# A change to a kernel

A Trainium2 kernel in raw Bass. Each change is traced through the code before it is run; then its result is given, and at the end why.

## The inputs

From the reference program:

~~~python
kernel_name = 'mk_hybrid_d1_jaxref_r8_3c020f'
~~~

The reference program's inputs, by name, type and shape:

~~~text
L0_attn_a_hidden_states: float32 [4, 512, 128]
L0_attn_a_rms1_w: float32 [128]
L0_attn_a_rms2_w: float32 [128]
L0_attn_a_in_proj_w: float32 [128, 512]
L0_attn_a_conv_w: float32 [256, 1, 4]
L0_attn_a_conv_b: float32 [256]
L0_attn_a_x_proj_w: float32 [256, 96]
L0_attn_a_dt_proj_w: float32 [64, 256]
L0_attn_a_dt_proj_b: float32 [256]
L0_attn_a_A_log: float32 [256, 16]
L0_attn_a_D_skip: float32 [256]
L0_attn_a_out_proj_w: float32 [256, 128]
L0_attn_a_router_w: float32 [128, 8]
L0_attn_a_Wg: float32 [8, 128, 512]
L0_attn_a_Wu: float32 [8, 128, 512]
L0_attn_a_Wd: float32 [8, 512, 128]
L0_attn_b_W_dq: float32 [64, 128]
L0_attn_b_W_uq: float32 [128, 64]
L0_attn_b_W_dkv: float32 [64, 128]
L0_attn_b_W_uk: float32 [128, 64]
L0_attn_b_W_uv: float32 [128, 64]
L0_attn_b_W_o: float32 [128, 128]
L0_ffn_w_gate: int32 [384, 128]
L0_ffn_w_up: int32 [384, 128]
L0_ffn_w_down: int32 [128, 384]
~~~

## The kernel

This version passes the check below. Parts that the changes do not touch are left out, as marked.

~~~python
from contextlib import ExitStack
import concourse.bass as bass
from concourse import mybir
F32 = mybir.dt.float32
BF16 = mybir.dt.bfloat16
F32R = mybir.dt.float32r
I32 = mybir.dt.int32
U32 = mybir.dt.uint32
ALU = mybir.AluOpType
ACT = mybir.ActivationFunctionType
AX = mybir.AxisListType.X
P = 128
EPS = 1e-5
NEG = -1.0e38
class Chain:
    def __init__(self, eng, sem):
        self.eng, self.sem, self.n = eng, sem, 0
    def link(self, ins):
        self.n += 1
        ins.then_inc(self.sem, 1)
        self.eng.wait_ge(self.sem, self.n)
def build(nc, x_in, rms1_w, rms2_w, in_proj_w, conv_w, conv_b, x_proj_w, dt_proj_w, dt_proj_b,
          A_log, D_skip, out_proj_w, router_w, Wg, Wu, Wd, W_dq, W_uq, W_dkv, W_uk, W_uv, W_o,
          w_gate, w_up, w_down, out):
    NB, L, D = x_in.shape
    NT = NB * L // P
    TB = L // P
    DI = in_proj_w.shape[1] // 2
    CT = DI // P
    NS = A_log.shape[1]
    DC = conv_w.shape[2]
    RK = dt_proj_w.shape[0]
    NE, _, FF = Wg.shape
    FT = FF // P
    HID = w_gate.shape[0]
    HT = HID // P
    QL, KVL = W_dq.shape[0], W_dkv.shape[0]
    NH, HS = 16, D // 16
    HG = 4
    HB = 2
    HL = HB * L
    QS = float(HS) ** -0.5
    DQ = 1.0 / 127.0
# ... lines 44 to 47 left out
    with ctx:
        def sb(name, shape, dt=F32):
            return ctx.enter_context(nc.sbuf_tensor(name, shape, dt))
        def sem(name):
            return ctx.enter_context(nc.semaphore(name))
        ps = ctx.enter_context(nc.psum_tensor("ps", [P, 8, 512], F32))
        def bank(k, n=1):
            return ps[:, k, :] if n == 1 else ps[:, k:k + n, :]
# ... lines 56 to 62 left out
        ident = sb("ident", [P, P])
# ... lines 64 to 80 left out
        ARENA = 32 * 1024
        arena = sb("arena", [P, ARENA])
        at = [0]
        LATE = 4 * CT * HL
        with nc.sbuf_tensor("late", [P, LATE], F32) as late:
# ... lines 86 to 89 left out
        x_lo = sb("x_lo", [P, NB, L], F32R)
        def late_carve(first, shape):
            n = 1
            for d in shape:
                n *= d
            names = " ".join(f"a{i}" for i in range(len(shape)))
            return late[:, first:first + n].rearrange(f"p ({names}) -> p {names}",
                                                      **{f"a{i}": d for i, d in enumerate(shape)})
        def carve(shape, dt=F32):
            n = 1
            for s in shape:
                n *= s
            words = n if dt != BF16 else n // 2
            a = arena[:, at[0]:at[0] + words]
            at[0] += words
            assert at[0] <= ARENA, at[0]
            if dt != F32:
                a = a.bitcast(dt)
            names = " ".join(f"a{i}" for i in range(len(shape)))
            if len(shape) == 1:
                return a
            return a.rearrange(f"p ({names}) -> p {names}", **{f"a{i}": s for i, s in enumerate(shape)})
# ... lines 112 to 130 left out
        dx = carve([CT, HL])
        dts = carve([HB, L])
        bc3 = carve([HL], BF16)
        scan_from = at[0]
        v = carve([HB, CT, L])
        u = carve([HB, CT, L])
        bcr = carve([HB, L])
        bcp = carve([HB, 2, L], BF16)
        v_to = at[0]
        at[0] = scan_from
        RING = 4
        dBx = late_carve(0, [RING, HL])
        hst = carve([2, HL])
        hC = carve([RING, HL])
        at[0] = max(at[0], v_to)
        wint = carve([3, HID], I32)
        wflt = carve([3, HID])
        adq, auq, adkv, auk, auv, ao = (carve([P]) for _ in range(6))
        auqT, aoT, aqqT, akT, av = (carve([P]) for _ in range(5))
        bs = carve([2, HL])
        at[0] = scan_from
        rmax = carve([NT, 8])
        ridx = carve([NT, 8], U32)
        req = carve([2, NT, NE])
        at[0] = moe_from
        sg = carve([2, L])
        hh = carve([2, FT, L])
        moe_to = at[0]
        at[0] = 0
        QR = 7 * HS
        MR = QR + 3
        SL = 3
# ... lines 163 to 217 left out
        s_pad = sem("attn_padding_ready")
        s_rs = sem("reciprocal_sum_ready")
        s_u = sem("softplus_log_ready")
        s_dl = sem("delta_ready")
        s_dx = sem("dx_ready")
        s_bps = sem("b_broadcast_done")
        s_cps = sem("c_broadcast_done")
        s_bs = sem("b_copied")
        s_da = sem("dA_ready")
        s_dbx = sem("dBx_ready")
        s_scan = sem("scan_done")
        s_hc = sem("hC_ready")
        s_ys = sem("y_summed")
        s_yg = sem("y_gated")
        s_op = sem("out_proj_done")
        s_r = sem("residual_ready")
        s_h2 = sem("h2_ready")
        s_tr2 = sem("h2_transposed")
        s_h2T = sem("h2T_ready")
        s_rt = sem("router_done")
        s_rx = sem("router_logits_copied")
        s_rs2 = sem("router_shifted")
        s_re = sem("router_exp")
        s_wt = sem("router_weights_ready")
        s_mw = [sem(f"expert_loaded{k}") for k in range(2)]
# ... lines 243 to 284 left out
        block = ctx.enter_context(nc.Block())
        def wait(eng, s, n):
            if not isinstance(n, int) or n > 0:
                eng.wait_ge(s, n)
        def tiles(b):
            return slice(TB * b, TB * b + TB)
        max_rows = bank(7).bitcast(BF16)[0:6 * (NH // 4), 0:L]
        def ffn_input(p, b):
            return (xT[:, 0, :], xT[:, 1, :], xE[:, 0:L], xT[:, 0, :])[b] if p else h2T[:, b, :]
        def o_bank(b, qt):
            return 6 if b == NB - 1 and qt % 2 else 7
        def tiles_of(h):
            return slice(2 * TB * h, 2 * TB * h + 2 * TB)
        def state_of(h, e, n):
            return (h * CT + e) * NS + n
        def mamba_in(h, c):
            return h2T[:, HB + c, :] if h else xT[:, c, :]
        loads = [(w1c[:, :], rms1_w.rearrange("(p o) -> p o", o=1)),
                 (w2c[:, :], rms2_w.rearrange("(p o) -> p o", o=1)),
                 (ipw[:, :], in_proj_w), (dtw[0:RK, :], dt_proj_w), (rw[:, :], router_w),
                 (convw[:, :, :], conv_w.rearrange("(e p) o k -> p e (o k)", p=P)),
                 (aneg[:, :, :], A_log.rearrange("(e p) n -> p e n", p=P)),
                 (opw[:, :, :], out_proj_w.rearrange("(e p) d -> p e d", p=P))]
        loads += [(dst[:, e:e + 1], src[e * P:e * P + P].rearrange("(p o) -> p o", o=1))
                  for e in range(CT) for dst, src in ((convb, conv_b), (dtb, dt_proj_b), (dsk, D_skip))]
        loads.append((xpw[:, :, :], x_proj_w.rearrange("(e p) n -> p e n", p=P)))
        def turn(rows, cols=P):
            turn.n += 1
            return ps[0:rows, (turn.n - 1) % 4, 0:cols]
        turn.n = 0
        prep = []
        for src, dst in ((0, wgT), (1, wuT), (2, None)):
# ... lines 317 to 329 left out
        NPREP = len(prep)
        turns = (((0, 0, 0), (0, 2, P)), ((1, 0, 0), (1, 2, P)), ((0, 1, 0), (1, 1, 2 * P)), ((0, 3, 0),), ((1, 3, 0),))
        TURNS = len(turns)
        PAIRS, UNITS, LAG = NH // 2, (NH // 4) * TB, 2
        HP = PAIRS // 2
        uses = {"qk": "qk_rest", "o_turn": "o_add"}
        PATTERN = (("maxima", 0, "use", "maxima", 1, "maxima", "values", "short"),
# ... lines 337 to 377 left out
        last = NB - 1
# ... lines 379 to 381 left out
        before = [[("f_turn", 0, 2), ("f_norm", 0, 3)], [("o_turn", last, 0), ("o_turn", last, 1)] + later]
# ... lines 383 to 391 left out
        def attend(parts, events):
            for name, *args in events:
                if name in parts:
                    parts[name](*args)
        @block.sync
        def _(sp):
# ... lines 398 to 400 left out
            for b in range(NB):
                sp.dma_start(x[:, tiles(b), :], xd[b]).then_inc(s_x[b], 16)
            sp.wait_ge(s_w, 16 * len(loads))
            for dst, src in (
                (wint[:, 0, :].rearrange("p (t d) -> p t d", t=HT), w_gate.rearrange("(t p) d -> p t d", p=P)),
# ... lines 406 to 409 left out
            ):
                sp.dma_start(dst, src).then_inc(s_aw, 16)
            with sp.Fori(0, NE // 2) as pair:
                e0 = pair * 2
# ... lines 414 to 427 left out
            def place_zeros(b):
                for r in range(2):
                    sp.dma_start(qq[64 * r + QR:64 * r + 64, b % SL, :, :],
                                 zeror[0:64 - QR, :].unsqueeze(1).to_broadcast([64 - QR, PAIRS, L])
                                 ).then_inc(s_qz[b], 16)
            def place(b, w, parts):
                g = b % SL
                for n, part in enumerate(((0, 0, 1, 0, 2, 1, 1), (0, 1, 0, 2, 0, 1, 2))[w]):
                    if part in parts:
                        for r in range(2):
                            rows = slice(64 * r + HS * n, 64 * r + HS * n + HS)
                            sp.dma_start(kz[rows, g, r, :, :] if w else qq[rows, g, :, :],
                                         qp[64 * r:64 * r + 64, w, part, :]).then_inc(s_qk[b][w], 16)
            def place_first(b, w):
                if b >= SL:
                    sp.wait_ge(s_s2, 2 * UNITS * (b - SL + 1))
                if w == 0 and b:
                    place_zeros(b)
                sp.wait_ge(s_qh, 2 * b + w + 1)
                place(b, w, (0,))
            def place_rest(b, w):
                sp.wait_ge(s_qp, 2 * (2 * b + w) + 2)
                place(b, w, (1, 2))
# ... lines 451 to 457 left out
        def _(pool):
            G = nc.gpsimd
# ... lines 460 to 478 left out
            def powers(col, width):
                asked[0] += 1
                pool.wait_ge(s_var, asked[0])
                G.tensor_tensor(small[:, 2, col:col + width], small[:, 1, col:col + width],
                                neghalf[:, col:col + width], ALU.pow).then_inc(s_rstd, 1)
            for h in range(HB):
                powers(2 * TB * h, 2 * TB)
                powers(2 * TB * h, 2 * TB)
            pool.wait_ge(s_aw, 16 * 9)
            G.tensor_copy(wflt[:, :, :], wint[:, :, :]).then_inc(s_wflt, 1)
            for h in range(HB):
                pool.wait_ge(s_dl, HB * h + 1)
                G.tensor_tensor(dx[:, :, 0:L], delta[:, :, 0:L], xc[:, :, 0:L], ALU.mult).then_inc(s_dx, 1)
                pool.wait_ge(s_dx, HB * h + HB)
                for e in range(CT):
                    for n in range(NS):
                        g = state_of(h, e, n)
                        pool.wait_ge(s_bs, g + 1)
                        wait(pool, s_scan, HB * (g - RING + 1))
                        G.tensor_tensor(dBx[:, g % RING, :], dx[:, e, :], bs[:, g % 2, :],
                                        ALU.mult).then_inc(s_dbx, 1)
                powers(2 * TB * h, 2 * TB)
            pool.wait_ge(s_op, NB)
            pool.wait_ge(s_wpc, NPREP)
            pool.wait_ge(s_wt, 1)
            ch.link(G.memset(vv[:, :, :, :, :].rearrange("p b t h w -> p (b t h) w"), 0.0))
            G.memset(vv[:, :, :, :, :].rearrange("p b t h w -> p (b t h) w")[:, :, HS:HS + 1],
                     1.0).then_inc(s_pad, 1)
            G.memset(onesr[:, :], 1.0)
            G.memset(zeror[:, :], 0.0).then_inc(s_pad, 1)
            G.memset(kz[:, :, :, :, :].rearrange("p g r j l -> p (g r j l)").bitcast(F32), 0.0).then_inc(s_pad, 1)
            def norm(b):
                powers(TB * b, TB)
            def add_output(b, qt):
                pool.wait_ge(s_yn, b * TB + qt + 1)
                G.tensor_tensor(x[:, TB * b + qt, :], x[:, TB * b + qt, :], yn[:, qt, :], ALU.add).then_inc(s_ya, 1)
            def split_qk(b, w):
                n = 2 * b + w
                pool.wait_ge(s_qr, n + 1)
                if b:
                    pool.wait_ge(s_qk[b - 1][w], 16 * 14)
                G.tensor_copy(qp[:, w, 1, :], qr[:, w, :]).then_inc(s_qp, 1)
                pool.wait_ge(s_qp, 2 * n + 1)
                G.tensor_tensor(qp[:, w, 2, :], qr[:, w, :], qp[:, w, 1, :], ALU.subtract).then_inc(s_qp, 1)
            def split_max(b, q):
                k, n = b % 2, 2 * b + q
                pool.wait_ge(s_mx, (2 * b + q + 1) * HP * TURNS)
                wait(pool, s_mt, n - 3)
                js = slice(HP * q, HP * q + HP)
                src, rest = nm[:, k, :, :, js], nr[:, k, :, :, js]
                first, second, third = (m3[:, k, q, :, :, c, :] for c in range(3))
                ch.link(G.tensor_copy(first, src))
                ch.link(G.tensor_tensor(rest, src, first, ALU.subtract))
                ch.link(G.tensor_copy(second, rest))
                G.tensor_tensor(third, rest, second, ALU.subtract).then_inc(s_m3, 1)
# ... lines 534 to 536 left out
        def _(act):
            S = nc.scalar
            ch = Chain(act, s_ach)
            for dst, src in loads:
                act.dma_start(dst, src).then_inc(s_w, 16)
            S.preload_act_table(ACT.Exp)
            act.wait_ge(s_w, 16 * len(loads))
            S.activation(aneg[:, :, :], aneg[:, :, :], ACT.Exp).then_inc(s_aexp, 1)
            def mamba_input(h, c, k):
                act.wait_ge(s_tr, HB * h + c + 1)
                S.activation(mamba_in(h, c), bank(k), ACT.Copy, scale=w1c[:, 0:1]).then_inc(s_xT, 1)
            for c in range(HB):
                mamba_input(0, c, c)
            def moe_input(h):
                for c in range(HB):
                    b = HB * h + c
                    act.wait_ge(s_tr2, b + 1)
                    S.activation(h2T[:, b, :], bank(4 + c), ACT.Copy, scale=w2c[:, 0:1]).then_inc(s_h2T, 1)
            def logits(h):
                act.wait_ge(s_rt, h + 1)
                S.copy(wtok[:, tiles_of(h), :],
                       ps[:, 7 * h, 0:2 * TB * NE].rearrange("p (t e) -> p t e", e=NE)).then_inc(s_rx, 1)
            for h in range(HB):
                if h:
                    act.wait_ge(s_op, HB * h)
                for c in range(HB):
                    b = HB * h + c
                    banks = ((2, 3, 4, 5), (6, 7, 0, 1))[c]
                    for e in range(CT):
                        act.wait_ge(s_ip, 4 * b + e + 1)
                        S.copy(xip[:, c, e, 4:4 + L], bank(banks[e])).then_inc(s_xi, 1)
                    for e in range(CT):
                        act.wait_ge(s_ip, 4 * b + 2 + e + 1)
# ... lines 570 to 584 left out
                for c in range(HB):
                    b = HB * h + c
                    act.wait_ge(s_pj, b + 1)
                    S.copy(dts[0:RK, c, :], ps[0:RK, (4, 0)[c], :]).then_inc(s_dts, 1)
                S.preload_act_table_set("natural_log_exp_and_others")
                for c in range(HB):
                    b = HB * h + c
                    act.wait_ge(s_v, b + 1)
                    ch.link(S.activation(u[:, c, :, :], u[:, c, :, :], ACT.Exp))
                    S.activation(u[:, c, :, :], u[:, c, :, :], ACT.Ln, bias=1.0).then_inc(s_u, 1)
                def copy_b(g):
                    act.wait_ge(s_bps, g + 1)
                    wait(act, s_dbx, g - 1)
                    S.copy(bs[:, g % 2, :].rearrange("p (c l) -> p c l", c=HB), bank(4, 2)).then_inc(s_bs, 1)
                def decay(g, e, n, c):
                    wait(act, s_scan, HB * (g - 1) + c + 1)
                    act.wait_ge(s_dl, HB * h + c + 1)
                    S.activation(bank(6 + c), delta[:, e, c * L:c * L + L], ACT.Exp,
                                 scale=aneg[:, e, n:n + 1]).then_inc(s_da, 1)
                first = state_of(h, 0, 0)
                copy_b(first)
                copy_b(first + 1)
                for e in range(CT):
                    for n in range(NS):
                        g = state_of(h, e, n)
                        decay(g, e, n, 0)
                        if g + 2 < first + CT * NS:
                            copy_b(g + 2)
                        decay(g, e, n, 1)
            for n, (src, _, _, _, dst, _) in enumerate(prep):
                act.wait_ge(s_wp, n + 1)
                if n in (NPREP - 2, NPREP - 6):
                    S.activation(dst.rearrange("p (r d j) -> p j r d", r=2, d=HS),
                                 src.rearrange("p (j r d) -> p j r d", r=2, d=HS), ACT.Copy,
                                 scale=QS if n == NPREP - 2 else 1.0).then_inc(s_wpc, 1)
                else:
                    S.copy(dst, src).then_inc(s_wpc, 1)
            moe_input(HB - 1)
            logits(HB - 1)
            act.wait_ge(s_rs2, 1)
            S.activation(wtok[:, :, :], wtok[:, :, :], ACT.Exp).then_inc(s_re, 1)
            S.preload_act_table(ACT.Silu)
            def turn(b):
                act.wait_ge(s_at, b + 1)
                wait(act, s_av, b)
                S.copy(xA[:, 0:L], bank(7)).then_inc(s_axT, 1)
            def first_part(b, w):
                act.wait_ge(s_aq, 2 * b + w + 1)
                if b:
                    act.wait_ge(s_qk[b - 1][w], 16 * 14)
                S.copy(qp[:, w, 0, :], bank(7)).then_inc(s_qh, 1)
            def vals(b):
                act.wait_ge(s_av, b + 1)
                act.wait_ge(s_pad, 3)
                S.copy(vv[:, b, :, :, 0:HS], bank(7).rearrange("p (t h d) -> p t h d", t=TB, d=HS)).then_inc(s_vv, 1)
            def place_max(b, q):
                n = 2 * b + q
                act.wait_ge(s_mt, n + 1)
                if b:
                    act.wait_ge(s_mp[b - 1][q], 32)
                S.copy(mrow[0:6 * HP, q, :], max_rows).then_inc(s_mr, 1)
                act.wait_ge(s_mr, n + 1)
                for r in range(2):
                    act.dma_start(qq[64 * r + QR:64 * r + MR, b % SL, HP * q:HP * q + HP, :],
                                  mrow[3 * HP * r:3 * HP * (r + 1), q, :]).then_inc(s_mp[b][q], 16)
            def exps(c, q):
                kt = c % TB
                if q == 0:
                    wait(act, s_pv, c - 1)
                act.wait_ge(s_s2, 2 * c + q + 1)
                S.activation(pt[:, c % 2, 2 * q:2 * q + 2, kt * P:L], ps[:, 2 * q:2 * q + 2, kt * P:L],
                             ACT.Exp).then_inc(s_ex, 1)
            def outputs(c):
                if c % TB == TB - 1:
                    b, n = c // UNITS, c // TB
                    act.wait_ge(s_pv, c + 1)
                    wait(act, s_ott, b * TB)
                    S.copy(ot[:, n % 4, :], bank(6)).then_inc(s_ot, 1)
            def f_turn(p, b):
                act.wait_ge(s_ft, p * NB + b + 1)
                S.copy(ffn_input(p, b), bank(6 + p)).then_inc(s_fxT, 1)
            parts = dict(f_turn=f_turn, turn=turn, qk=first_part, vals=vals, place_max=place_max, scores=exps, values=outputs)
            def experts(e0, more):
                for j in range(2 * NB):
                    for f in range(FT):
                        m = e0 * (NB * FT) + (j * FT + f)
                        act.wait_ge(s_g, m + 1)
                        act.wait_ge(s_hm, m + 1)
                        S.activation(sg[:, f % 2, :], bank(f % 2), ACT.Silu).then_inc(s_sg, 1)
                        if not more and (j, f) in in_moe:
                            attend(parts, in_moe[j, f])
# ... lines 676 to 678 left out
            def ffn(p):
                attend(parts, before[p])
                for b in range(NB):
                    for f in range(HT):
                        m = (p * NB + b) * HT + f
                        act.wait_ge(s_fg, m + 1)
                        wait(act, s_fh, m - 1)
                        S.activation(fsg[:, m % 2, :], bank(m % 2), ACT.Silu, scale=DQ).then_inc(s_fs, 1)
                        attend(parts, in_ffn[p].get((b, f), []))
# ... lines 688 to 693 left out
        def _(dve):
            V = nc.vector
            ch = Chain(dve, s_dch)
            count = {"var": 0}
            def moments(src, b, n=TB):
                t0 = TB * b
                for j in range(n):
                    last = V.bn_stats(stats[:, t0 + j, :], src[:, t0 + j, :])
                ch.link(last)
                for j in range(n):
                    last = V.bn_aggr(mv[:, t0 + j, :], stats[:, t0 + j, :])
                ch.link(last)
            def power(n):
                count["var"] += 1
                n.then_inc(s_var, 1)
                dve.wait_ge(s_rstd, count["var"])
            def normalise(dst, src, t, rcol):
                return V.tensor_scalar(dst, src, mv[:, t, 0:1], rcol, ALU.subtract, ALU.mult)
            for c in range(HB):
# ... lines 713 to 738 left out
            dve.wait_ge(s_const, 2)
            dve.wait_ge(s_w, 16 * len(loads))
            dve.wait_ge(s_aexp, 1)
            V.tensor_scalar(aneg[:, :, :], aneg[:, :, :], -1.0, None, ALU.mult)
# ... lines 743 to 750 left out
            def split_input(b):
                dve.wait_ge(s_h2T, b + 1)
                ch.link(V.tensor_copy(x_hi[:, b, :], h2T[:, b, :]))
                V.tensor_tensor(x_lo[:, b, :], h2T[:, b, :], x_hi[:, b, :].bitcast(F32),
                                ALU.subtract).then_inc(s_hs, 1)
            def split_expert(e, k):
                dve.wait_ge(s_mw[k], (e - k) * 24 + 48)
                w, hi, lo = (a[:, k, 0:2, :].rearrange("p w f -> p (w f)") for a in (moew, w_hi, w_lo))
                V.tensor_copy(hi, w).then_inc(s_wh, 1)
                dve.wait_ge(s_wh, e + 1)
                V.tensor_tensor(lo, w, hi.bitcast(F32), ALU.subtract).then_inc(s_ws, 1)
            input_norm(1)
            for h in range(HB):
                for c in range(HB):
                    b = HB * h + c
                    dve.wait_ge(s_xi, 2 * b + 2)
                    acc = v[:, c, 1, :]
                    V.tensor_scalar(acc, xip[:, c, 1, 1:1 + L], convw[:, 1, 0:1], None, ALU.mult).then_inc(s_cc, 1)
                    for k in range(1, DC):
                        dve.wait_ge(s_cc, (DC - 1) * b + k)
                        V.scalar_tensor_tensor(acc, xip[:, c, 1, 1 + k:1 + k + L], convw[:, 1, k:k + 1], acc,
                                               ALU.mult, ALU.add).then_inc(s_cd if k == DC - 1 else s_cc, 1)
                for c in range(HB):
                    b = HB * h + c
# ... lines 775 to 785 left out
                for c in range(HB):
# ... lines 787 to 791 left out
                    V.scalar_tensor_tensor(u[:, c, :, :], v[:, c, :, :], -1.0, v[:, c, :, :],
                                           ALU.mult, ALU.min).then_inc(s_v, 1)
                for c in range(HB):
                    b = HB * h + c
                    dve.wait_ge(s_u, b + 1)
                    V.scalar_tensor_tensor(delta[:, :, c * L:c * L + L], v[:, c, :, :], 0.0, u[:, c, :, :],
                                           ALU.max, ALU.add).then_inc(s_dl, 1)
                dve.wait_ge(s_dl, HB * h + HB)
                V.tensor_tensor(dx[:, :, L:HL], delta[:, :, L:HL], xc[:, :, L:HL], ALU.mult).then_inc(s_dx, 1)
                def scan(g, c):
                    cs = slice(c * L, c * L + L)
                    dve.wait_ge(s_da, HB * g + c + 1)
                    if c == 0:
                        dve.wait_ge(s_dbx, g + 1)
                    wait(dve, s_hc, g - 1)
                    V.tensor_tensor_scan(hst[:, g % 2, cs], bank(6 + c), dBx[:, g % RING, cs], 0.0,
                                         ALU.mult, ALU.add).then_inc(s_scan, 1)
                def weigh(g):
                    dve.wait_ge(s_cps, g + 1)
                    dve.wait_ge(s_scan, HB * g + HB)
                    wait(dve, s_ys, g - RING + 1)
                    V.tensor_tensor(hC[:, g % RING, :].rearrange("p (c l) -> p c l", c=HB),
                                    hst[:, g % 2, :].rearrange("p (c l) -> p c l", c=HB),
                                    bank(2, 2), ALU.mult).then_inc(s_hc, 1)
                def gate(e):
                    dve.wait_ge(s_ys, state_of(h, e, NS))
                    V.tensor_tensor(zs[:, e, :].rearrange("p (c l) -> p c l", c=HB), bank(0, 2),
                                    zs[:, e, :].rearrange("p (c l) -> p c l", c=HB), ALU.mult).then_inc(s_yg, 1)
                for e in range(CT):
                    for n in range(NS):
                        g = state_of(h, e, n)
                        scan(g, 0)
                        if e or n:
                            weigh(g - 1)
                        if e and n == 1:
                            gate(e - 1)
                        scan(g, 1)
                weigh(state_of(h, CT, -1))
                if h == HB - 1:
                    split_expert(0, 0)
                gate(CT - 1)
                for c in range(HB):
                    b = HB * h + c
                    dve.wait_ge(s_op, b + 1)
                    V.tensor_tensor(r[:, tiles(b), :], bank(4 + c).rearrange("p (j d) -> p j d", j=TB),
# ... lines 837 to 870 left out
            ch.link(V.tensor_tensor(req[:, 0], req[:, 0], req[:, 1], ALU.add))
            V.tensor_tensor(wtok[:, :, :], wtok[:, :, :], req[:, 0], ALU.mult).then_inc(s_wt, 1)
            split_input(3)
            dve.wait_ge(s_wt, 1)
            def experts(e0, more):
                def hidden(j, f):
                    m = e0 * (NB * FT) + (j * FT + f)
                    dve.wait_ge(s_sg, m + 1)
                    dve.wait_ge(s_u2, m + 1)
                    if f == 0:
                        dve.wait_ge(s_dn, e0 * NB + j + 7)
                    V.tensor_tensor(hh[:, j % 2, f, :], sg[:, f % 2, :], bank(2 + f % 2), ALU.mult).then_inc(s_hm, 1)
                def add(j):
                    b = j % NB
                    dve.wait_ge(s_dn, e0 * NB + j + 9)
                    for t in range(TB):
                        last = V.scalar_tensor_tensor(r[:, TB * b + t, :], ps[:, 4 + j % 2, t * P:t * P + P],
                                                      wtok[:, TB * b + t, bass.ds(e0 + j // NB, 1)],
                                                      r[:, TB * b + t, :], ALU.mult, ALU.add)
                    last.then_inc(s_acc, 1)
# ... lines 891 to 904 left out
            def layernorm_start(b):
                sl = slice(TB * b, TB * b + TB)
                moments(x, b)
                count["var"] += 1
                V.tensor_scalar(small[:, 1, sl], mv[:, sl, 1], EPS, None, ALU.add).then_inc(s_var, 1)
            def layernorm_end(b, k, done):
                dve.wait_ge(s_rstd, count["var"])
                for j in range(TB):
                    t = TB * b + j
                    last = normalise(nb[:, k, j, :], x[:, t, :], t, small[:, 2, t:t + 1])
                last.then_inc(done, 1)
            turned = [(s_tr2, NB)]
            def norm(b):
                dve.wait_ge(s_fa, b + 1)
                layernorm_start(b)
            def f_norm(p, b):
                if p == 0:
                    dve.wait_ge(s_acc, 2 + (NE - 1) * NB + b + 1)
                    ch.link(V.tensor_tensor(x[:, tiles(b), :], x[:, tiles(b), :], r[:, tiles(b), :], ALU.add))
                else:
                    dve.wait_ge(s_ya, TB * (b + 1))
                layernorm_start(b)
            def normalise_block(b):
                dve.wait_ge(*turned[0])
                layernorm_end(b, b % 2, s_an)
                turned[0] = (s_at, b + 1)
            def f_normalise(p, b):
                dve.wait_ge(*turned[0])
                layernorm_end(b, b % 2, s_fn)
                turned[0] = (s_ft, p * NB + b + 1)
            def rest_part(b, w):
                dve.wait_ge(s_qh, 2 * b + w + 1)
                wait(dve, s_qp, 2 * (2 * b + w - 2) + 2)
                V.tensor_tensor(qr[:, w, :], bank(7), qp[:, w, 0, :], ALU.subtract).then_inc(s_qr, 1)
            def maxima(b, j, n):
                m = (b * PAIRS + j) * TURNS + n
                dve.wait_ge(s_s1, m + 1)
                if b >= 2 and j == n == 0:
                    dve.wait_ge(s_m3, 2 * b - 2)
                wait(dve, s_mx, m - 1)
                for r, qt, col in turns[n]:
                    w = (qt + 1) * P
# ... lines 947 to 951 left out
            def finish(b, qt):
                n = b * TB + qt + 1
                dve.wait_ge(s_ott, n)
                o = bank(o_bank(b, qt)).rearrange("p (h w) -> p h w", w=32)
                V.reciprocal(rs[:, qt, :], o[:, :, HS]).then_inc(s_rs, 1)
                dve.wait_ge(s_rs, n)
                wait(dve, s_ya, n - TB)
                V.tensor_tensor(yn[:, qt, :].rearrange("p (h d) -> p h d", d=HS), o[:, :, 0:HS],
                                rs[:, qt, :].unsqueeze(2).to_broadcast([P, NH, HS]), ALU.mult).then_inc(s_yn, 1)
# ... lines 961 to 964 left out
            def ffn(p):
                def hid(b, f):
                    m = (p * NB + b) * HT + f
                    dve.wait_ge(s_fs, m + 1)
                    dve.wait_ge(s_fu, m + 1)
                    if f == 0:
                        wait(dve, s_fd, p * NB + b - 1)
                    V.tensor_tensor(fhh[:, b % 2, f, :], fsg[:, m % 2, :], bank(2 + m % 2), ALU.mult).then_inc(s_fh, 1)
                def add(b):
                    q = p * NB + b
                    dve.wait_ge(s_fd, q + 1)
                    V.scalar_tensor_tensor(x[:, tiles(b), :], bank(4 + b % 2).rearrange("p (j d) -> p j d", j=TB),
                                           DQ * DQ, x[:, tiles(b), :], ALU.mult, ALU.add).then_inc(s_fa, 1)
                attend(parts, before[p])
                for b in range(NB):
# ... lines 980 to 990 left out
        def _(pe):
            T = nc.tensor
            def mm(o, l, rr, start=True, stop=True):
                return T.matmul(o, l, rr, start=start, stop=stop)
            pe.wait_ge(s_const, 2)
            def turn_input(h, c, k):
                pe.wait_ge(s_nb, HB * h + c + 1)
                for j in range(TB):
                    last = T.transpose(ps[:, k, j * P:j * P + P], nb[:, c, j, :], ident[:])
                last.then_inc(s_tr, 1)
            for c in range(HB):
                turn_input(0, c, c)
            def prepare():
                pe.wait_ge(s_wflt, 1)
                pe.wait_ge(s_aw, 16 * 9)
                for n, (o, l, rr, turned, _, need) in enumerate(prep):
                    wait(pe, s_wpc, max(need, n - 3))
                    (T.transpose(o, l, rr) if turned else mm(o, l, rr)).then_inc(s_wp, 1)
                pe.wait_ge(s_wpc, NPREP)
            def turn_h2(h):
                for c in range(HB):
                    b = HB * h + c
                    pe.wait_ge(s_h2, b + 1)
                    for j in range(TB):
                        last = T.transpose(ps[:, 4 + c, j * P:j * P + P], nb[:, c, j, :], ident[:])
                    last.then_inc(s_tr2, 1)
            def router(h):
                pe.wait_ge(s_h2T, HB * h + HB)
                for c in range(HB):
                    for j in range(TB):
                        t = c * TB + j
                        last = mm(ps[:, 7 * h, t * NE:t * NE + NE], h2T[:, HB * h + c, j * P:j * P + P], rw[:])
                last.then_inc(s_rt, 1)
            pe.wait_ge(s_w, 16 * len(loads))
            pe.wait_ge(s_dconst, 1)
            for h in range(HB):
# ... lines 1027 to 1029 left out
                for c in range(HB):
                    banks = ((2, 3, 4, 5), (6, 7, 0, 1))[c]
                    for m in range(4):
                        mm(bank(banks[m]), ipw[:, m * P:m * P + P], mamba_in(h, c)).then_inc(s_ip, 1)
                for c in range(HB):
                    b = HB * h + c
# ... lines 1036 to 1062 left out
                for c in range(HB):
                    b = HB * h + c
                    pe.wait_ge(s_dts, b + 1)
                    for e in range(CT):
                        mm(bank((2, 6)[c] + e), dtw[0:RK, e * P:e * P + P], dts[0:RK, c, :]).then_inc(s_dtp, 1)
                pe.wait_ge(s_v, HB * h + HB)
                pe.wait_ge(s_bc3, HB * h + HB)
                def row(n):
                    return sel[0:96, n, :]
                def spread_b(g):
                    n = g % NS
                    wait(pe, s_bs, g)
                    for c in range(HB):
                        last = mm(bank(4 + c), row(n), bc3[0:96, c * L:c * L + L])
                    last.then_inc(s_bps, 1)
                def spread_c(g):
                    n = g % NS
                    for c in range(HB):
                        last = mm(bank(2 + c), row(n + NS), bc3[0:96, c * L:c * L + L])
                    last.then_inc(s_cps, 1)
                def skip(e):
                    for c in range(HB):
                        mm(bank(c), dskd[:, e, :], xc[:, e, c * L:c * L + L], stop=False)
                def ysum(g):
                    for c in range(HB):
                        last = mm(bank(c), ident[:], hC[:, g % RING, c * L:c * L + L], start=False,
                                  stop=(g % NS == NS - 1))
                    last.then_inc(s_ys, 1)
                first, end = state_of(h, 0, 0), state_of(h, CT, 0)
                spread_b(first)
                spread_c(first)
                skip(0)
                spread_b(first + 1)
                spread_b(first + 2)
                for g in range(first, end):
                    if g > first:
                        pe.wait_ge(s_hc, g)
                        spread_c(g)
                    if g + 3 < end:
                        spread_b(g + 3)
                    if g > first:
                        if (g - 1) % NS == 0 and g - 1 > first:
                            pe.wait_ge(s_yg, 2 * h + 1)
                            skip(1)
                        ysum(g - 1)
                pe.wait_ge(s_hc, end)
                ysum(end - 1)
                pe.wait_ge(s_yg, 2 * h + 2)
                for c in range(HB):
                    for j in range(TB):
                        for e in range(CT):
                            last = mm(ps[:, 4 + c, j * P:j * P + P], zs[:, e, c * L + j * P:c * L + j * P + P],
                                      opw[:, e, :], start=(e == 0), stop=(e == CT - 1))
                    last.then_inc(s_op, 1)
            prepare()
            pe.wait_ge(s_r, NB)
            turn_h2(HB - 1)
            router(HB - 1)
            def experts(e0, more):
                def gate_up(j, f):
                    k, b = j // NB, j % NB
                    m = e0 * (NB * FT) + (j * FT + f)
                    fs = slice(f * P, f * P + P)
                    if k == f == 0:
                        pe.wait_ge(s_hs, b + 1)
                    pe.wait_ge(s_hm, m + 1)
                    for i, done in enumerate((s_g, s_u2)):
                        o = bank(2 * i + f % 2)
                        mm(o, w_hi[:, k, i, fs], x_hi[:, b, :], True, False)
                        mm(o, w_hi[:, k, i, fs], x_lo[:, b, :], False, False)
                        mm(o, w_lo[:, k, i, fs], x_hi[:, b, :], False, True).then_inc(done, 1)
                def down(j):
                    k = j // NB
                    pe.wait_ge(s_hm, e0 * (NB * FT) + (j * FT + FT + 2))
                    pe.wait_ge(s_acc, e0 * NB + j + 1)
                    for t in range(TB):
                        for f in range(FT):
                            last = mm(ps[:, 4 + j % 2, t * P:t * P + P], hh[:, j % 2, f, t * P:t * P + P],
                                      moew[:, k, 2, f * P:f * P + P], start=(f == 0), stop=(f == FT - 1))
                    last.then_inc(s_dn, 1)
# ... lines 1143 to 1153 left out
            def bank7(reader, count):
                for s, n in bank7_read[0]:
                    pe.wait_ge(s, n)
                bank7_read[0] = list(zip(reader, count))
            def turn(b):
                pe.wait_ge(s_an, b + 1)
                bank7((s_axT,), (b + 1,))
                for j in range(TB):
                    last = T.transpose(ps[:, 7, j * P:j * P + P], nb[:, b % 2, j, :], ident[:])
                last.then_inc(s_at, 1)
            def qk(b, w):
                bank7((s_qh, s_qr), (2 * b + w + 1,) * 2)
                pe.wait_ge(s_axT, b + 1)
                mm(bank(7), (wqq, mT)[w][:], xA[:, 0:L]).then_inc(s_aq, 1)
            def vals(b):
                bank7((s_vv,), (b + 1,))
                for j in range(TB):
                    last = mm(ps[:, 7, j * P:j * P + P], xA[:, j * P:j * P + P], vx[:])
                last.then_inc(s_av, 1)
            def maxima(b, j, n):
                if j == n == 0:
                    for w in range(2):
                        pe.wait_ge(s_qk[b][w], 16 * 14)
                    pe.wait_ge(s_qz[b], 32)
                m = (b * PAIRS + j) * TURNS + n
                wait(pe, s_mx, m - 1)
                for r, qt, col in turns[n]:
                    w = (qt + 1) * P
                    last = mm(ps[:, 4 + m % 2, col:col + w], qq[:, b % SL, j, qt * P:qt * P + P],
                              kz[:, b % SL, r, j, 0:w])
                last.then_inc(s_s1, 1)
            def place_max(b, q):
                n = 2 * b + q
                pe.wait_ge(s_m3, n + 1)
                bank7((s_mr,), (n + 1,))
                for qt in range(TB):
                    last = T.transpose(max_rows[:, qt * P:qt * P + P],
                                       m3[:, b % 2, q, qt, :, :, :].rearrange("p r c j -> p (r c j)"), identb[:])
                last.then_inc(s_mt, 1)
            def scores(c, q):
                b, u, kt = c // UNITS, c // TB % 4, c % TB
                if c % (UNITS // 2) == 0 and q == 0:
                    pe.wait_ge(s_mp[b][u // 2], 32)
                wait(pe, s_ex, 2 * (c - 1) + q + 1)
                for r in range(2):
                    mm(ps[:, 2 * q + r, kt * P:L], kz[:, b % SL, r, 2 * u + q, kt * P:kt * P + P],
                       qq[:, b % SL, 2 * u + q, kt * P:L], stop=False)
                for r in range(2):
                    last = mm(ps[:, 2 * q + r, kt * P:kt * P + P], identb[:], kmask[:], start=False)
                last.then_inc(s_s2, 1)
            def values(c):
                b, u, kt = c // UNITS, c // TB % 4, c % TB
                pe.wait_ge(s_ex, 2 * c + 2)
                if kt == 0:
                    wait(pe, s_ot, c // TB)
                for g in range(4):
                    last = mm(ps[32 * g:32 * g + 32, 6, kt * P:L], vv[:, b, kt, 4 * u + g, :],
                              pt[:, c % 2, g, kt * P:L], start=(kt == 0), stop=(kt == TB - 1))
                last.then_inc(s_pv, 1)
            def finish(b, qt):
                pe.wait_ge(s_ot, 4 * (b + 1))
                if o_bank(b, qt) == 7:
                    bank7((s_yn,), (b * TB + qt + 1,))
                elif qt > 1:
                    pe.wait_ge(s_yn, b * TB + qt - 1)
                for u in range(4):
                    last = T.transpose(ps[:, o_bank(b, qt), u * P:u * P + P], ot[:, u, qt * P:qt * P + P], ident[:])
                last.then_inc(s_ott, 1)
            def f_turn(p, b):
                pe.wait_ge(s_fn, p * NB + b + 1)
                if p:
                    bank7((s_fxT,), (p * NB + b + 1,))
                else:
                    wait(pe, s_fxT, b)
                for j in range(TB):
                    last = T.transpose(ps[:, 6 + p, j * P:j * P + P], nb[:, b % 2, j, :], ident[:])
                last.then_inc(s_ft, 1)
# ... lines 1231 to 1237 left out
                def gate_up(b, f):
                    m = (p * NB + b) * HT + f
                    wait(pe, s_fh, m - 1)
                    mm(bank(m % 2), wgT[:, f * P:f * P + P], ffn_input(p, b)).then_inc(s_fg, 1)
                    mm(bank(2 + m % 2), wuT[:, f * P:f * P + P], ffn_input(p, b)).then_inc(s_fu, 1)
                def down(b):
                    q = p * NB + b
                    pe.wait_ge(s_fh, q * HT + HT)
                    if q == 0:
                        pe.wait_ge(s_acc, 2 + NE * NB)
                    wait(pe, s_fa, q - 1)
                    for t in range(TB):
                        for f in range(HT):
                            last = mm(ps[:, 4 + b % 2, t * P:t * P + P], fhh[:, b % 2, f, t * P:t * P + P],
                                      wdT[:, f, :], start=(f == 0), stop=(f == HT - 1))
                    last.then_inc(s_fd, 1)
# ... lines 1254 to 1268 left out
_INS = ["hidden_states", "rms1_w", "rms2_w", "in_proj_w", "conv_w", "conv_b", "x_proj_w", "dt_proj_w",
        "dt_proj_b", "A_log", "D_skip", "out_proj_w", "router_w", "Wg", "Wu", "Wd"]
_INS = ["L0_attn_a_" + n for n in _INS] + ["L0_attn_b_" + n for n in
                                           ("W_dq", "W_uq", "W_dkv", "W_uk", "W_uv", "W_o")]
_INS += ["L0_ffn_" + n for n in ("w_gate", "w_up", "w_down")]
_SHAPE = (4, 512, 128)
def kernel(**inputs):
# ... lines 1276 to 1281 left out
    for name in _INS:
        a = _np.ascontiguousarray(inputs[name])
        arrays[f"in_{name}"] = a
        args.append(nc.dram_tensor(f"in_{name}", a.shape, _mybir.dt.from_np(a.dtype), kind="ExternalInput").ap())
    out = nc.dram_tensor("out_0", _SHAPE, _mybir.dt.float32, kind="ExternalOutput").ap()
# ... lines 1287 to 1290 left out
~~~

## The check

Each version is built for the chip and then run in the instruction-level simulator with its race detector on. The run must end, and the outputs must be finite and agree with the reference within bounds. A version can fail by a data race, a semaphore race, a deadlock, NaN or inf, wrong values, a read of memory that it has not written, or a refusal by the build. The simulator fills memory that was never written with NaN and refuses most reads of bytes that still belong to an earlier tile.

## Change 1, to the kernel above

~~~diff
--- before.py
+++ after.py
@@ -140,8 +140,11 @@
         at[0] = scan_from
         RING = 4
         dBx = late_carve(0, [RING, HL])
-        hst = carve([2, HL])
+        HST = 4
+        hst = carve([HST, HL])
         hC = carve([RING, HL])
+        cp = late_carve(RING * HL, [HL])
+        hCp = late_carve(RING * HL + HL, [2, HL])
         at[0] = max(at[0], v_to)
         wint = carve([3, HID], I32)
         wflt = carve([3, HID])
@@ -227,6 +230,8 @@
         s_dbx = sem("dBx_ready")
         s_scan = sem("scan_done")
         s_hc = sem("hC_ready")
+        s_cp = sem("c_copied")
+        s_hp = sem("hC_on_pool_ready")
         s_ys = sem("y_summed")
         s_yg = sem("y_gated")
         s_op = sem("out_proj_done")
@@ -297,6 +302,19 @@
             return slice(2 * TB * h, 2 * TB * h + 2 * TB)
         def state_of(h, e, n):
             return (h * CT + e) * NS + n
+        ON_POOL, POOL_LAG, SUM_LAG = (1, 4, 7, 10), 3, 5
+        on_pool = [g for g in range(HB * CT * NS) if g % NS in ON_POOL]
+        on_dve = [g for g in range(HB * CT * NS) if g % NS not in ON_POOL]
+        sums = []
+        for g in range(HB * CT * NS):
+            if g - SUM_LAG in on_pool:
+                sums.append(g - SUM_LAG)
+            if g in on_dve:
+                sums.append(g)
+        def pool_count(g):
+            return len([p for p in on_pool if p <= g])
+        def dve_count(g):
+            return len([d for d in on_dve if d <= g])
         def mamba_in(h, c):
             return h2T[:, HB + c, :] if h else xT[:, c, :]
         loads = [(w1c[:, :], rms1_w.rearrange("(p o) -> p o", o=1)),
@@ -497,6 +515,14 @@
                         wait(pool, s_scan, HB * (g - RING + 1))
                         G.tensor_tensor(dBx[:, g % RING, :], dx[:, e, :], bs[:, g % 2, :],
                                         ALU.mult).then_inc(s_dbx, 1)
+                        p = g - POOL_LAG
+                        if p in on_pool:
+                            m = pool_count(p)
+                            pool.wait_ge(s_cp, m)
+                            pool.wait_ge(s_scan, HB * p + HB)
+                            if m > 2:
+                                pool.wait_ge(s_ys, sums.index(on_pool[m - 3]) + 1)
+                            G.tensor_tensor(hCp[:, m % 2, :], hst[:, p % HST, :], cp[:, :], ALU.mult).then_inc(s_hp, 1)
                 powers(2 * TB * h, 2 * TB)
             pool.wait_ge(s_op, NB)
             pool.wait_ge(s_wpc, NPREP)
@@ -601,6 +627,10 @@
                     act.wait_ge(s_dl, HB * h + c + 1)
                     S.activation(bank(6 + c), delta[:, e, c * L:c * L + L], ACT.Exp,
                                  scale=aneg[:, e, n:n + 1]).then_inc(s_da, 1)
+                def copy_c(g):
+                    act.wait_ge(s_cps, g + 1)
+                    wait(act, s_hp, pool_count(g) - 1)
+                    S.copy(cp[:, :].rearrange("p (c l) -> p c l", c=HB), bank(2, 2)).then_inc(s_cp, 1)
                 first = state_of(h, 0, 0)
                 copy_b(first)
                 copy_b(first + 1)
@@ -611,6 +641,8 @@
                         if g + 2 < first + CT * NS:
                             copy_b(g + 2)
                         decay(g, e, n, 1)
+                        if g - 1 in on_pool:
+                            copy_c(g - 1)
             for n, (src, _, _, _, dst, _) in enumerate(prep):
                 act.wait_ge(s_wp, n + 1)
                 if n in (NPREP - 2, NPREP - 6):
@@ -803,15 +835,21 @@
                     dve.wait_ge(s_da, HB * g + c + 1)
                     if c == 0:
                         dve.wait_ge(s_dbx, g + 1)
-                    wait(dve, s_hc, g - 1)
-                    V.tensor_tensor_scan(hst[:, g % 2, cs], bank(6 + c), dBx[:, g % RING, cs], 0.0,
+                    if g >= HST:
+                        if g - HST in on_pool:
+                            dve.wait_ge(s_hp, pool_count(g - HST))
+                        else:
+                            dve.wait_ge(s_hc, dve_count(g - HST))
+                    V.tensor_tensor_scan(hst[:, g % HST, cs], bank(6 + c), dBx[:, g % RING, cs], 0.0,
                                          ALU.mult, ALU.add).then_inc(s_scan, 1)
                 def weigh(g):
                     dve.wait_ge(s_cps, g + 1)
                     dve.wait_ge(s_scan, HB * g + HB)
-                    wait(dve, s_ys, g - RING + 1)
-                    V.tensor_tensor(hC[:, g % RING, :].rearrange("p (c l) -> p c l", c=HB),
-                                    hst[:, g % 2, :].rearrange("p (c l) -> p c l", c=HB),
+                    d = on_dve.index(g)
+                    if d >= RING:
+                        dve.wait_ge(s_ys, sums.index(on_dve[d - RING]) + 1)
+                    V.tensor_tensor(hC[:, d % RING, :].rearrange("p (c l) -> p c l", c=HB),
+                                    hst[:, g % HST, :].rearrange("p (c l) -> p c l", c=HB),
                                     bank(2, 2), ALU.mult).then_inc(s_hc, 1)
                 def gate(e):
                     dve.wait_ge(s_ys, state_of(h, e, NS))
@@ -821,7 +859,7 @@
                     for n in range(NS):
                         g = state_of(h, e, n)
                         scan(g, 0)
-                        if e or n:
+                        if (e or n) and g - 1 in on_dve:
                             weigh(g - 1)
                         if e and n == 1:
                             gate(e - 1)
@@ -1084,8 +1122,15 @@
                     for c in range(HB):
                         mm(bank(c), dskd[:, e, :], xc[:, e, c * L:c * L + L], stop=False)
                 def ysum(g):
+                    if g in on_pool:
+                        m = pool_count(g)
+                        pe.wait_ge(s_hp, m)
+                        src = hCp[:, m % 2, :]
+                    else:
+                        pe.wait_ge(s_hc, dve_count(g))
+                        src = hC[:, on_dve.index(g) % RING, :]
                     for c in range(HB):
-                        last = mm(bank(c), ident[:], hC[:, g % RING, c * L:c * L + L], start=False,
+                        last = mm(bank(c), ident[:], src[:, c * L:c * L + L], start=False,
                                   stop=(g % NS == NS - 1))
                     last.then_inc(s_ys, 1)
                 first, end = state_of(h, 0, 0), state_of(h, CT, 0)
@@ -1096,7 +1141,10 @@
                 spread_b(first + 2)
                 for g in range(first, end):
                     if g > first:
-                        pe.wait_ge(s_hc, g)
+                        if g - 1 in on_pool:
+                            pe.wait_ge(s_cp, pool_count(g - 1))
+                        else:
+                            pe.wait_ge(s_hc, dve_count(g - 1))
                         spread_c(g)
                     if g + 3 < end:
                         spread_b(g + 3)
@@ -1104,8 +1152,10 @@
                         if (g - 1) % NS == 0 and g - 1 > first:
                             pe.wait_ge(s_yg, 2 * h + 1)
                             skip(1)
-                        ysum(g - 1)
-                pe.wait_ge(s_hc, end)
+                        if g - 1 - SUM_LAG in on_pool:
+                            ysum(g - 1 - SUM_LAG)
+                        if g - 1 in on_dve:
+                            ysum(g - 1)
                 ysum(end - 1)
                 pe.wait_ge(s_yg, 2 * h + 2)
                 for c in range(HB):
~~~

### Trace

1. Hunks in the diff's order.
- Carves: `hst` grows from 2 to HST = 4 slots of HL. `cp` takes `late` words from RING*HL, and `hCp` takes two slots after it.
- Semaphores `s_cp` and `s_hp` are new.
- Tables: `ON_POOL`, `POOL_LAG` = 3, `SUM_LAG` = 5, `on_pool`, `on_dve`, `sums` and two count functions.
- GpSimd: after dBx(g), a product for state p = g-3 into `hCp[m % 2]`, incrementing `s_hp`.
- ScalarE: `copy_c` copies banks 2-3 to `cp` and increments `s_cp`; it is called after `decay(g, e, n, 1)`.
- DVE: the scan's `s_hc` wait is replaced by a wait for the reader of slot g-4. `weigh` uses ring index d. Pool states skip `weigh`.
- PE: `ysum` takes its source by owner; `spread_c` waits by owner; pool states are summed late; the wait `s_hc, end` goes.

2. Numbers. `_SHAPE` gives NB = 4, L = 512, D = 128, so HL = 1024. The banks of the projections give CT = 2. `sel[0:96, ...]` fits three parts of 2*NS rows, so NS = 16. There are 64 states: h = 0 has 0..31, h = 1 has 32..63. `on_pool` is 1, 4, 7, 10, 17, 20, 23, 26, then 33 and so on; each half has 8 pool and 24 DVE states.

3. Space. `LATE` = 8192 words; dBx takes 0-4095, `cp` 4096-5119, `hCp` 5120-7167, inside the carve. What else lies in `late` at words 4096 up depends on left-out lines, so nothing is claimed there. In the arena, `hst` + `hC` now reach 8192 words past `scan_from`, against 6144 for v, u, bcr and bcp, so later carves move up 2048 words. The total against ARENA = 32768 cannot be formed.

4. Is each new operand legal? The pool product reads `hst` and `cp` and writes `hCp`, all SBUF. `cp` exists because GpSimd cannot read PSUM, as the Trainium skill's PSUM page states; ScalarE reads the banks instead. This is legal.

5. First trips: who writes `cp` before the pool reads it? PE at g = 1 issues `spread_c(1)` after `s_hc` >= 1. ScalarE at g = 2 runs `copy_c(1)`: it waits `s_cps` >= 2, and the `s_hp` wait is 0 and dropped. `s_cp` becomes 1. PE at g = 2 waits `s_cp` >= 1 before `spread_c(2)` overwrites banks 2-3. The pool at g = 4 has p = 1, m = 1, and waits `s_cp` >= 1 and `s_scan` >= 4. The bytes are written and ordered.

6. Can `copy_c(4)` overwrite `cp` during the pool's read? It runs at ScalarE's g = 5 and waits `s_hp` >= pool_count(4) - 1 = 1. The read is complete by then.

7. Can scan(5) overwrite `hst[1]` under the pool? g - HST = 1 is in `on_pool`, so the scan waits `s_hp` >= 1. The pool issues that product after dBx(4), which needs `s_scan` >= 2 and `s_bs` >= 5; ScalarE copies b(4) at its g = 2. No cycle arises there. For scan(4), state 0 is a DVE state, so it waits `s_hc` >= 1.

8. Middle trip: is slot reuse of `hCp` ordered? p = 7 has m = 3 and waits for the sum of state 1. `sums` begins 0, 2, 3, 5, 1, 6, so the count is 5. PE at g = 7 has g-1 = 6: it runs `ysum(1)`, since 6-5 = 1, and then `ysum(6)`. The orders agree, so `s_ys` >= 5 does mean state 1 is summed.

9. The crossing from e = 0 to e = 1. PE at g = 16 has g-1 = 15, so it runs `ysum(10)` and `ysum(15)`, completing 16 sums. At g = 17 it waits `s_yg` >= 1 and then runs `skip(1)`. DVE's `gate(0)` at n = 1 waits `s_ys` >= 16, which is reached. This boundary holds because the loop runs on past it.

10. Last trip: does the loop reach the last late sum? For h = 0, `for g in range(first, end)` ends at g = 31. The late sum there tests g-1-SUM_LAG = 25, which is not in `on_pool`. State 26 would need g = 32. After the loop the code has only `ysum(end - 1)`, which is ysum(31).
`sums`, by contrast, is built with g itself: at g = 31 it tests 31-5 = 26 and appends 26 before 31. So the table expects a sum that PE never issues in h = 0.

11. Could h = 1 issue it? There the body is guarded by `if g > first`, so the first trip is g = 33, testing 27. State 26 is never summed.

12. Count of `s_ys` in h = 0. By PE's g = 31, 23 DVE states (those up to 30) and 7 pool states (1, 4, 7, 10, 17, 20, 23) are summed: 30. `ysum(31)` makes 31. DVE's `gate(1)` executes `dve.wait_ge(s_ys, state_of(h, e, NS))` = state_of(0, 1, 16) = 32. The printed increments of `s_ys` are all in `ysum`, so the value stops at 31.

13. Does everything reach that point? `weigh(31)` has d = 23 and waits for state 27: 20 DVE plus 6 pool sums, so 26, reached at PE's g = 28. `ysum(31)` waits `s_hc` >= 24, which `weigh(31)` supplies. PE then stands at `pe.wait_ge(s_yg, 2 * h + 2)` = 2, which only `gate(1)` can supply. DVE stands at `s_ys` >= 32. Each waits for the other.

14. Other engines: the pool finishes its products (p = 26 at g = 29) and then stands in `powers`, waiting on DVE's `s_var`. ScalarE in h = 1 waits `s_op` >= 2, which PE signals only after the stuck wait. None can release `s_ys`.

15. Is there an earlier failure? After `copy_c`, banks 2-3 are protected by `s_cp`; `hC` reuse goes by `sums`, whose order matches PE up to state 30. `hst` slots 2-3 now lie over `u`, whose last reader is the delta step, and DVE waits `s_dl` >= 2 before scanning. The remaining doubts, the arena total and the rest of `late`, rest on left-out lines.

16. Weighing: the missing sum of state 26 is certain on every schedule, and it stops DVE at 32 against 31 and PE at `s_yg` 2 in the first half. Without the wait the sum would also be short by one state, but the wait is met first. The forecast is a hang.

Verdict before the run: it deadlocks (chance of passing: 2 in 100).

### Result

The version deadlocked.

~~~text
DeadlockException: Deadlock detected!
simulate(): machine quiescent with 54 timeline(s) still parked — deadlock:
  core 0 I-1102: parked on SemWait { wait: SyncWait { sync_type: semaphore, id: 150, ant_name: Some("out_proj_done"), wait_mode: sem_ge_imm, wait_value: Some(2), wait_reg: None }, receive_overhead_ns: 4 }
  core 0 I-2787: parked on SemWait { wait: SyncWait { sync_type: semaphore, id: 148, ant_name: Some("y_summed"), wait_mode: sem_ge_imm, wait_value: Some(32), wait_reg: None }, receive_overhead_ns: 7 }
  core 0 I-424: parked on SemWait { wait: SyncWait { sync_type: semaphore, id: 115, ant_name: Some("variance_ready"), wait_mode: sem_ge_imm, wait_value: Some(5), wait_reg: None }, receive_overhead_ns: 35 }
[cut]
~~~

## Trying a fix

Steps 10 to 13 found this. `y_summed` parked at 32 is `gate(1)`, with 31 sums issued because state 26 is skipped; `out_proj_done` at 2 and `variance_ready` at 5 are ScalarE and GpSimd behind it. State 58 is skipped likewise in the second half.

~~~diff
--- before.py
+++ after.py
@@ -1157,4 +1157,6 @@
                         if g - 1 in on_dve:
                             ysum(g - 1)
+                if end - 1 - SUM_LAG in on_pool:
+                    ysum(end - 1 - SUM_LAG)
                 ysum(end - 1)
                 pe.wait_ge(s_yg, 2 * h + 2)
~~~

PE now sums 26 before 31 and 58 before 63, as `sums` lists them, so `s_ys` reaches 32 and 64 and the stop flag stays on the last sum. The new risk is the first run of the second half: `ysum(58)` reads `hCp` while `split_expert(0, 0)` may write, and whether `w_hi` or `w_lo` shares those bytes rests on left-out lines. The arena total passed the build. Chance of passing: 77 in 100.

The patched version passed the check.

The run confirms that the two added lines end the deadlock and that no second fault was hidden behind it in the simulator; the patched version was not run on a chip. The patch cures the fault and gives up none of the change. Whether `w_hi` or `w_lo` could share bytes with `hCp` was a doubt about left-out lines. The race detector reported nothing there, though the printed lines still do not show the layout.

## Why change 1 failed

The rule is the code's own count: where a consumer waits for the full total, a loop that does some of its work a fixed lag late must be drained of that lag, and the engine that drains it must do so before it waits on that consumer. `sums` is built with g itself, while PE's loop body handles g - 1, so the table's last row has to be issued after the loop. Before the change every state was summed one trip late, and the single `ysum(end - 1)` drained that lag.

A chip would hang too: the deciding rule is the code's own count, and the Trainium skill's page on hangs names unsatisfiable semaphore waits as a cause. Not run.

The trace in hindsight. The forecast before the first run was right. Steps 10 to 12 decided it and hold. Step 3 is loose where it says that later carves move up: those from `wint` to `bs` do, while `rmax`, `ridx` and `req` start again at `scan_from`. The value NS = 16 in step 2 was inferred from `sel[0:96, ...]`, and CT = 2 from the projection banks; the message's 32 equals 2 * NS with CT = 2. Steps 3 and 15 left the arena total and the rest of `late` open because lines are left out; the patched version keeps those carves, so the build and simulator accept them. Step 14's two waits appear in the message. PE's wait on `s_yg` in step 13 is not in its printed part.

To carry over. When a change delays some of a loop's work by a fixed lag, evaluate the lagged index on the last trip and count the total increments against the consumer's final wait. Check that every state that lag leaves behind is still issued, after the loop or elsewhere, before the issuing engine waits on that consumer.
